# A change to a kernel

A Trainium2 kernel in raw Bass for eight cores. Each change is traced through the code before it is run; then its result is given, and at the end why.

## The inputs

From the reference program:

~~~python
kernel_name = 'mk_recurrent_d1_jaxref_1024_6fef3e'
def setup_inputs(seed: int = 0):
    np.random.seed(seed)
    _w = jnp.asarray
    def _L0_attn_setup():
        import jax, jax.numpy as jnp
        import numpy as np
        DIM = 1024
        NUM_HEADS = 16
        HEAD_DIM = DIM // NUM_HEADS
        EPS = 1e-06
        def _apply_rope(q, k):
            B, N, H, D = q.shape
            half = D // 2
            freqs = 1.0 / 10000 ** (jnp.arange(0, half, dtype=jnp.float32) / half)
            t = jnp.arange(N, dtype=jnp.float32)
            freqs = jnp.outer(t, freqs)
            emb = jnp.concatenate([freqs, freqs], axis=-1)
            cos = jnp.cos(emb)[None, :, None, :]
            sin = jnp.sin(emb)[None, :, None, :]
            def rot(x):
                x1, x2 = (x[..., :half], x[..., half:])
                return jnp.concatenate([-x2, x1], axis=-1)
            return (q * cos + rot(q) * sin, k * cos + rot(k) * sin)
        def _rmsnorm(x, scale):
            var = jnp.mean(jnp.square(x.astype(jnp.float32)), axis=-1, keepdims=True)
            return (x * jax.lax.rsqrt(var + EPS) * scale).astype(x.dtype)
        key = jax.random.key(seed)
        ks = jax.random.split(key, 6)
        B, N = (4, 2048)
        x = jax.random.normal(ks[0], (B, N, DIM), dtype=jnp.float32)
        lim_qkv = float(np.sqrt(6.0 / (DIM + 3 * DIM)))
        w_qkv = jax.random.uniform(ks[1], (DIM, 3 * DIM), jnp.float32, -lim_qkv, lim_qkv)
        q_scale = jnp.ones((HEAD_DIM,), jnp.float32)
        k_scale = jnp.ones((HEAD_DIM,), jnp.float32)
        lim_p = float(np.sqrt(6.0 / (DIM + DIM)))
        w_proj = jax.random.uniform(ks[2], (DIM, DIM), jnp.float32, -lim_p, lim_p)
        b_proj = jnp.zeros((DIM,), jnp.float32)
        return {'x': x, 'w_qkv': w_qkv, 'q_scale': q_scale, 'k_scale': k_scale, 'w_proj': w_proj, 'b_proj': b_proj}
    _L0_attn_in = _L0_attn_setup()
    def _L0_ffn_setup():
        import jax, jax.numpy as jnp
        import numpy as np
        DIM = 1024
        HIDDEN = 3072
        SCALE = 1.0 / 127.0
        def _dequant(w_int, dtype):
            return w_int.astype(dtype) * jnp.asarray(SCALE, dtype)
        key = jax.random.key(seed)
        k_x, k_g, k_u, k_d = jax.random.split(key, 4)
        x = jax.random.normal(k_x, (4, 2048, DIM), dtype=jnp.float32)
        w_gate = jax.random.randint(k_g, (HIDDEN, DIM), -127, 128, dtype=jnp.int32)
        w_up = jax.random.randint(k_u, (HIDDEN, DIM), -127, 128, dtype=jnp.int32)
        w_down = jax.random.randint(k_d, (DIM, HIDDEN), -127, 128, dtype=jnp.int32)
        return {'x': x, 'w_gate': w_gate, 'w_up': w_up, 'w_down': w_down}
    _L0_ffn_in = _L0_ffn_setup()
    _d = {
        "L0_attn_x": _L0_attn_in["x"],
        "L0_attn_w_qkv": _L0_attn_in["w_qkv"],
        "L0_attn_q_scale": _L0_attn_in["q_scale"],
        "L0_attn_k_scale": _L0_attn_in["k_scale"],
        "L0_attn_w_proj": _L0_attn_in["w_proj"],
        "L0_attn_b_proj": _L0_attn_in["b_proj"],
        "L0_ffn_w_gate": _L0_ffn_in["w_gate"],
        "L0_ffn_w_up": _L0_ffn_in["w_up"],
        "L0_ffn_w_down": _L0_ffn_in["w_down"],
    }
    _x0 = _d["L0_attn_x"]
    _d["L0_attn_x"] = jax.random.normal(jax.random.fold_in(jax.random.key(seed), 1), (4, 8192, 1024), dtype=_x0.dtype)
    del _x0
    return _d
~~~

## The kernel

This version passes the check below. Parts that the changes do not touch are left out, as marked.

~~~python
import numpy as np
import concourse.bass as bass
import concourse.mybir as mybir
from concourse.bass_utils import run_bass_kernel_spmd
F32 = mybir.dt.float32
BF16 = mybir.dt.bfloat16
I32 = mybir.dt.int32
AF = mybir.ActivationFunctionType
ALU = mybir.AluOpType
AXX = mybir.AxisListType.X
D = 1024
HD = 64
HID = 3072
NTOT = 8192
NOWN = 4096
TT = 512
NT = NTOT // TT
NTO = NOWN // TT
NC = D // 128
NPAIR = 8
NPG = 4
NQT = NTO
NCH = NTOT // 128
# ... lines 24 to 31 stand in the diff
        self.sem = sem
        self.n = 0
    def up(self, ins):
        ins.then_inc(self.sem, 1)
        self.n += 1
# ... lines 37 to 53 stand in the diff
    def add_load(self, pg, t):
        self.loads.append((pg, t))
        return len(self.loads) - 1
    def add_job(self, pg, t, kind, s):
# ... lines 58 to 65 stand in the diff
            j = self.add_job(0, t, 1, s)
            prep += [("h", j, 0), ("h", j, 1)]
        for pg in range(1, NPG):
            for t in range(NT):
# ... lines 70 to 73 left out
                if t < NTO:
                    q = self.add_job(pg, t, 1, s)
                    prep += [("h", q, 0), ("h", q, 1)]
                prep.append(("v", vn, 1, s))
# ... lines 78 to 150 stand in the diff
                self.last_of_load[self.jobs[s[1]][3]] = s
            elif s[0] == "v":
                self.last_of_load[s[3]] = s
        self.last_job_of_load, self.job_no = {}, {}
        for j, (pg, t, kind, s) in enumerate(self.jobs):
# ... lines 156 to 175 stand in the diff
                if s[2]:
                    post(i + 1, ("ra", s[1]), ("rb", s[1]), ("rc", s[1]), ("rd", s[1]))
            elif s[0] == "b":
                self.act[i + 3].append(("lk", s[1]))
                self.act[i + 4].append(("rk", s[1]))
                post(i + 6, ("re", s[1], 0), ("re", s[1], 1))
            elif s[0] == "v" and s[2]:
# ... lines 183 to 189 stand in the diff
            elif s[0] == "o":
                post(i + 1, ("ox", s[1], s[2]))
        cost = {"nz": 0.85, "na": 0.7, "zr": 0.85, "no": 0.7, "ra": 1.35, "rb": 0.7, "rc": 1.35,
                "rd": 0.7, "re": 0.7, "ww": 1.25, "gy": 0.7, "ox": 0.7}
# ... lines 194 to 207 stand in the diff
                self.dve[i].append(s)
# ... lines 209 to 215 left out
                elif s[0] == "ox":
# ... lines 217 to 235 stand in the diff
                assert seen[("no", Q)] < seen[("ev", "pv", 4 * Q + 8)]
        self.loads_on_sync()
    def loads_on_sync(self):
        sy = self.sync
# ... lines 240 to 244 left out
        for P in range(NPAIR):
# ... lines 246 to 253 left out
            if P:
# ... lines 255 to 263 stand in the diff
            wave[self.at[("u", NHC * (ft - 1) - 1)] + 1].append(("xn", ft))
        for n in range(NHC * NTO):
            wave[f0 - 6 if n < 4 else self.at[("g", n - 4)] + 1].append(("wg", n))
# ... lines 267 to 273 stand in the diff
        for qt in range(NQT):
            Q = NQT * (NPAIR - 1) + qt
# ... lines 276 to 286 left out
def build_program():
# ... lines 288 to 309 left out
    plan = Plan()
    jobs, loads = plan.jobs, plan.loads
    from contextlib import ExitStack
    with ExitStack() as es:
        E = es.enter_context
        def sb(name, cols, dt):
            return E(nc.sbuf_tensor(name, [128, cols], dt))
        onesD = sb("onesD", 128, BF16)
        bones = sb("bones", 128, BF16)
        onesz = sb("onesz", 32, BF16)
# ... lines 320 to 333 left out
        vb = sb("vb", NTOT, BF16)
# ... lines 335 to 338 left out
        def at(byte, cols, dt=BF16):
            n = cols if dt == BF16 else 2 * cols
            o = byte // 2
            assert o + n <= PH
            sl = ph[:, o:o + n]
            return sl if dt == BF16 else sl.bitcast(dt)
        def three(ap, n):
            return ap.rearrange("p (c n) -> p c n", n=n)
        w = [three(at(0, 6144), 768), three(at(12288, 6144), 768)]
# ... lines 348 to 371 stand in the diff
        wp = at(0, NC * D)
        ob = [three(at(24576, 4096), TT), three(at(32768, 4096), TT)]
# ... lines 374 to 385 left out
        pf = [E(nc.psum_tensor("pf0", [128, 512], F32)), E(nc.psum_tensor("pf1", [128, 512], F32))]
        def sbank(k):
            return psc[:, 512 * k:512 * (k + 1)]
        def sem(name):
            return E(nc.semaphore(name))
        def sems(name, n):
            return [sem("%s%d" % (name, k)) for k in range(n)]
        s_con, s_wp, s_x0 = sem("s_con"), sem("s_wp"), sems("s_x0", 4)
        s_xf, s_cs, s_w, s_xp = sems("s_xf", 3), sems("s_cs", 3), sems("s_w", 2), sems("s_xp", 2)
        s_k, s_v, s_q = sems("s_k", 4), sems("s_v", 4), sems("s_q", 8)
        s_xn, s_wg, s_wu, s_wd = sems("s_xn", 2), sems("s_wg", 4), sems("s_wu", 4), sems("s_wd", 2)
        s_ob, s_ox = sems("s_ob", 2), sems("s_ox", 2)
# ... lines 398 to 400 left out
        p_s1, p_s2, p_h, p_b, p_v = (sem(x) for x in ("p_s1", "p_s2", "p_h", "p_b", "p_v"))
        p_s, p_f, p_o = (sem(x) for x in ("p_s", "p_f", "p_o"))
        a_c, a_m, a_ms, a_rstd, a_xb, a_xsq, a_raw, a_sq, a_v, a_rk, a_ln = (
            sem(x) for x in ("a_c", "a_m", "a_ms", "a_rstd", "a_xb", "a_xsq", "a_raw", "a_sq",
                             "a_v", "a_rk", "a_ln"))
        a_exp, a_th, a_ty = (sem(x) for x in ("a_exp", "a_th", "a_ty"))
        v_c, v_con, v_var, v_b, v_ln, v_ro, v_ks = (
            sem(x) for x in ("v_c", "v_con", "v_var", "v_b", "v_ln", "v_ro", "v_ks"))
        v_f, v_o, v_nz, v_ww, v_gy, v_ox, v_ot, q_sq = (
            sem(x) for x in ("v_f", "v_o", "v_nz", "v_ww", "v_gy", "v_ox", "v_ot", "q_sq"))
        NPJ = NT + 1
        def ev(s):
            return plan.event[s] + 1
        def slot(g):
            return ring[:, (g % RING) * 1024:(g % RING) * 1024 + 1024]
# ... lines 416 to 427 left out
        def _(sy):
# ... lines 429 to 499 left out
            sy.wait_ge(p_s2, NT)
# ... lines 501 to 507 stand in the diff
                        if n < NT + 2:
                            sy.wait_ge(p_v, 2 * (n - 1))
                            sy.wait_ge(p_h, 2 * NPJ)
                        else:
                            sy.wait_ge(p_f, ev(plan.last_of_load[n - 2]))
# ... lines 513 to 601 left out
        def _(gp):
# ... lines 603 to 605 left out
            def squares(j, f):
                gp.wait_ge(v_f, ev(("h", j, f)))
                if j - 2 >= NPJ:
                    gp.wait_ge(p_f, ev(("b", j - 2)))
                else:
                    gp.wait_ge(p_b, min(j - 1, NPJ))
                gp.tensor_tensor(out=sq[j % 2][f][:, :], in0=raw[j % 2][f][:, :],
# ... lines 613 to 619 stand in the diff
                        if pg == 2:
                            gp.wait_ge(p_f, ev(plan.last_of_load[NT + NTO - 2]))
                        elif pg == 3:
                            gp.wait_ge(p_f, ev(plan.last_of_load[NT + NTO - 2 + NT]))
# ... lines 624 to 651 left out
                    elif s[0] == "os":
                        Q = s[1]
# ... lines 654 to 657 left out
                    elif s[0] == "gs":
                        ft, dd = divmod(s[1], NC)
                        gp.wait_ge(v_gy, s[1] + 1)
                        gp.dma_start(out=g_scr[ft][:, dd, :], in_=gst[:, :]).then_inc(g_g, 16)
                    elif s[0] == "xs":
                        _, qt, oo = s
                        k = NC * qt + oo
                        gp.wait_ge(v_ot, k + 1)
                        gp.dma_start(out=out_fm[oo * 128:(oo + 1) * 128, qt * TT:(qt + 1) * TT],
# ... lines 667 to 695 stand in the diff
                    te.wait_ge(a_xb, u + 1)
# ... lines 697 to 709 left out
                if u >= 2:
# ... lines 711 to 717 stand in the diff
                    if t == 0:
                        te.wait_ge(s_w[0], 16)
                    for n, j in enumerate(plan.pre_jobs[t]):
                        for f in range(2):
# ... lines 722 to 733 stand in the diff
                if c == 0:
                    te.wait_ge(s_q[qt], 64 * (P + 1))
                if qt == 0 and c % 16 == 0:
                    te.wait_ge(s_k[c // 16], 64 * (P + 1))
# ... lines 738 to 746 left out
            def pv(g):
                Q, c = divmod(g, NCH)
                P, qt = divmod(Q, NQT)
                first, last = g % 16 == 0, g % 16 == 15
                if first:
                    te.wait_ge(v_f, plan.before[("pv", g // 16)])
                    if qt == 0:
                        te.wait_ge(s_v[c // 16], 16 * (P + 1))
                te.wait_ge(a_exp, g + 1)
                pr = slot(g)
                out = pf[plan.bank[("pv", g // 16)]]
                te.matmul(out[0:64, :], vb[:, c * 128:c * 128 + 64], pr[:, 0:512],
                          start=first, stop=last, tile_position=(0, 0))
                i = te.matmul(out[64:128, :], vb[:, c * 128 + 64:(c + 1) * 128],
# ... lines 761 to 817 stand in the diff
            te.wait_ge(a_raw, 2 * NPJ)
            te.wait_ge(a_v, 2 * NT)
# ... lines 820 to 837 stand in the diff
            te.wait_ge(a_exp, NU)
            te.wait_ge(s_wp, 16)
            te.wait_ge(s_ob[qt % 2], 16 * (qt // 2 + 1))
            for oo in range(NC):
                if oo == 6:
                    te.wait_ge(v_f, ev(("pv", NB - 1)))
                elif oo == 7:
                    te.wait_ge(v_f, ev(("z", NB - 1)))
                for dd in range(NPAIR - 1):
                    te.matmul(outs[oo], wp[:, dd * D + oo * 128:dd * D + (oo + 1) * 128],
                              ob[qt % 2][:, dd, :], start=dd == 0, stop=False)
            te.wait_ge(v_o, NPAIR * NQT)
            dd = NPAIR - 1
# ... lines 851 to 855 left out
        def _(sc):
# ... lines 857 to 878 left out
            for u in range(NT + 2):
# ... lines 880 to 901 left out
                if u >= 2:
                    for j in plan.pre_jobs[u - 2]:
                        sc.wait_ge(p_b, j + 1)
                        if j:
                            sc.wait_ge(a_rk, j)
# ... lines 907 to 915 stand in the diff
                    for n, j in enumerate(plan.pre_jobs[t]):
                        for f in range(2):
                            sc.wait_ge(p_h, 2 * j + f + 1)
# ... lines 919 to 925 left out
                        if n == 0:
                            for f in range(2):
# ... lines 928 to 930 left out
                                sc.activation(
                                    out=vst[:, :, 2 * f:2 * f + 2, :],
                                    in_=sbank(4 + f).rearrange("p (c q d) -> p q c d", c=2, q=2),
# ... lines 934 to 940 stand in the diff
                    sc.wait_ge(p_s, g + 1)
                    if g >= RING and (g - RING) % 16 == 0:
                        sc.wait_ge(p_f, ev(("z", (g - RING) // 16)))
                    b = 2 * (g % 3)
                    sc.activation(out=slot(g), in_=psc[:, 512 * b:512 * b + 1024], func=AF.Exp,
                                  bias=cbias[:, 0:1], scale=1.0).then_inc(a_exp, 1)
                for s in plan.act[i]:
                    if s[0] == "lk":
# ... lines 949 to 960 stand in the diff
                        if not ffn:
                            ffn = True
                            sc.preload_act_table_set("exp_and_others")
                            sc.wait_ge(v_ks, len(jobs))
# ... lines 965 to 971 stand in the diff
                        sc.wait_ge(v_f, ev(("d", m, 2)))
# ... lines 973 to 977 left out
        def _(ve):
            tick = Tick(v_c)
# ... lines 980 to 1008 left out
            def rope(j, step):
# ... lines 1010 to 1013 left out
                if step == 0:
# ... lines 1015 to 1017 left out
                    else:
# ... lines 1019 to 1026 stand in the diff
                        out=mm[1][:, :], in0=r1[:, :], scalar=s1, in1=si, op0=ALU.mult,
# ... lines 1028 to 1034 stand in the diff
                                                    in1=c, op0=ALU.mult, op1=ALU.mult))
                    read["m3"] = tick.up(ve.scalar_tensor_tensor(
                        out=mm[3][:, :], in0=r0[:, :], scalar=s0, in1=si, op0=ALU.mult,
# ... lines 1038 to 1044 stand in the diff
                    ve.wait_ge(a_rk, j + 1)
                    ve.wait_ge(v_ro, j + 1)
# ... lines 1047 to 1056 stand in the diff
                if u < NT:
                    ve.wait_ge(p_s2, u + 1)
                    ve.wait_ge(a_ms, u + 1)
                    ve.scalar_tensor_tensor(out=vrow, in0=sbank(1), scalar=1.0 / D, in1=vrow,
                                            op0=ALU.mult, op1=ALU.subtract).then_inc(v_var, 1)
# ... lines 1062 to 1108 left out
            def evict(s):
                ve.wait_ge(p_f, ev(s))
                ps = pf[plan.bank[s]][:, :]
                if s[0] == "h":
# ... lines 1113 to 1116 left out
                    ve.tensor_copy(out=raw[j % 2][f][:, :], in_=ps).then_inc(v_f, 1)
                elif s[0] == "v":
                    _, vn, f, _ = s
                    stored_v(ve, vn)
                    ve.tensor_copy(out=vst[:, :, 2 * f:2 * f + 2, :],
# ... lines 1122 to 1129 stand in the diff
                    if n == 0:
                        ve.wait_ge(v_ks, len(jobs))
# ... lines 1132 to 1140 stand in the diff
                    n = s[1]
                    ve.wait_ge(v_ww, n // 2 + 1)
                    ft, hh = divmod(n, NHC)
# ... lines 1144 to 1179 left out
            def stage(s):
# ... lines 1181 to 1203 left out
                elif s[0] == "no":
                    Q = s[1]
# ... lines 1206 to 1215 left out
                elif s[0] == "ww":
                    n = s[1]
                    ve.wait_ge(a_th, n + 1)
# ... lines 1219 to 1225 stand in the diff
                    ve.wait_ge(a_ty, m + 1)
# ... lines 1227 to 1231 left out
                elif s[0] == "ox":
# ... lines 1233 to 1239 stand in the diff
            for s in (("nz", Q, 0), ("nz", Q, 1), ("na", Q), ("zr", Q, 0), ("zr", Q, 1),
                      ("zr", Q, 2), ("zr", Q, 3), ("no", Q)):
                stage(s)
            outs = [sbank(k) for k in range(6)]
            outs += [pf[plan.bank[(x, NB - 1)]][:, :] for x in ("pv", "z")]
            for oo in range(NC):
                k = NC * (NQT - 1) + oo
                ve.wait_ge(p_o, oo + 1)
                product(k, NQT - 1, oo, outs[oo]).then_inc(v_ox, 1)
                ve.wait_ge(v_ox, oo + 1)
                residual(k, NQT - 1, oo)
    return nc
def _rope_tables(npos):
    half = 32
# ... lines 1254 to 1277 left out
    for pg in range(NPG):
# ... lines 1279 to 1305 left out
    for core in range(8):
# ... lines 1307 to 1312 left out
        in_maps.append(dict(x_t=np.ascontiguousarray(xt), wq_t=wq_t, wp_t=wp_t,
                            b_projt=b_projt, scl4=scl4, sclr=sclr, wg_t=wg_t, wu_t=wu_t,
                            wd_t=wd_t, cs_t=np.ascontiguousarray(c_c)))
    res = run_bass_kernel_spmd(nc, in_maps, core_ids=list(range(8)))
    out = np.empty((B, N, C), dtype=np.float32)
    for core in range(8):
# ... lines 1319 to 1322 left out
~~~

## The check

Each version is built for the chip and then run in the instruction-level simulator with its race detector on. The run must end, and the outputs must be finite and agree with the reference within bounds. A version can fail by a data race, a semaphore race, a deadlock, NaN or inf, wrong values, a read of memory that it has not written, or a refusal by the build. The simulator fills memory that was never written with NaN and refuses most reads of bytes that still belong to an earlier tile.

## Change 1, to the kernel above

~~~diff
--- before.py
+++ after.py
@@ -24,8 +24,10 @@
 NU = NPAIR * NQT * NCH
 NB = NU // 16
 NI = NB * 8
+NL = NI + 8
 RING = 24
 NHC = HID // 128
+NFG = NTO * (2 * NHC + 3 * NC)
 Q127 = float(1.0 / 127.0)
 class Tick:
     def __init__(self, sem):
@@ -37,17 +39,17 @@
         return self.n
     def hold(self, eng):
         eng.wait_ge(self.sem, self.n)
-SLOT = (1, 3, 6, 7)
-PVS = {0: (0, 6), 2: (6, 11), 4: (11, 16)}
+LAG = 6
 class Plan:
     def __init__(self):
         self.jobs = [(0, 0, 0, 0), (0, 0, 1, 0)] + [(0, t, 0, t) for t in range(1, NT)]
         self.loads = [(0, t) for t in range(NT)]
         self.pre_jobs = [[0, 1]] + [[t + 1] for t in range(1, NT)]
-        self.dve = [[] for _ in range(NI + 2)]
-        self.act = [[] for _ in range(NI + 2)]
-        self.pool = [[] for _ in range(NI + 4)]
-        self.sync = [[] for _ in range(NI + 4)]
+        self.pe = [[] for _ in range(NL)]
+        self.dve = [[] for _ in range(NL)]
+        self.act = [[] for _ in range(NL)]
+        self.pool = [[] for _ in range(NL + 2)]
+        self.sync = [[] for _ in range(NL + 2)]
         self.fill()
         self.number()
         self.place()
@@ -58,8 +60,6 @@
         self.jobs.append((pg, t, kind, s))
         return len(self.jobs) - 1
     def fill(self):
-        slots = [2, 3] + [8 * v + 4 + r for v in range(NB) for r in SLOT]
-        slots = [i for i in slots if i < NI + 2]
         prep = []
         for t in range(1, NTO):
             s = self.add_load(0, t)
@@ -78,73 +78,82 @@
         ffn = []
         for ft in range(NTO):
             n0 = NHC * ft
-            ffn += [("g", n0), ("g", n0 + 1)]
+            ffn += [("g", n0 + n) for n in range(4)]
             for n in range(0, NHC, 2):
-                if n + 2 < NHC:
-                    ffn += [("g", n0 + n + 2), ("g", n0 + n + 3)]
+                if n + 4 < NHC:
+                    ffn += [("g", n0 + n + 4), ("g", n0 + n + 5)]
                 ffn += [("u", n0 + n), ("u", n0 + n + 1)]
             for m in range(NC * ft, NC * (ft + 1)):
                 ffn += [("d", m, 0), ("d", m, 1), ("d", m, 2)]
+        outs = {}
+        for qt in range(NQT - 1):
+            w0 = 4 * (NQT * (NPAIR - 1) + qt) + 5
+            per = 2 if qt < NQT - 2 else 3
+            for oo in range(NC):
+                outs.setdefault(w0 + oo // per, []).append(("o", qt, oo))
+        end = 4 * NQT * (NPAIR - 1) + 3
         self.at = {}
-        self.group_at = {}
         due = []
-        def put(i, s):
-            self.at[s] = i
-            self.group_at.setdefault(i, []).append(s)
-        i, todo = 0, list(prep)
-        while todo or due:
-            v, j = divmod(i - 4, 8)
-            ready = [x for x in due if x[0] <= i]
-            if i in slots and todo:
-                s = todo[0]
-                if not (s[0] == "h" and s[1] >= NT + 3 and
-                        self.at.get(("b", s[1] - 2), NI) > i - (4 if s[2] == 0 else 6)):
-                    todo.pop(0)
-                    put(i, s)
+        start = None
+        for v in range(-1, NB):
+            mine = []
+            while prep and len(mine) < 4 and sum(x[0] == "h" for x in mine + prep[:1]) < 4:
+                mine.append(prep.pop(0))
+            if not prep and not mine and not due and start is None:
+                start = v + 1
+            if start is not None and start <= v < end:
+                done = (v - start) * NFG // (end - start)
+                mine = ffn[done:(v + 1 - start) * NFG // (end - start)]
+            mine += outs.get(v, [])
+            self.part(v, mine, due)
+    def part(self, v, groups, due):
+        i0 = 8 * v + LAG
+        steps = []
+        if v >= 0:
+            steps = [(("pv", v), k, 16) for k in range(16)] + [(("z", v), k, 8) for k in range(8)]
+        for s in groups:
+            steps += [(s, k, 8) for k in range(8)]
+        total, k = len(steps), 0
+        for r in range(8):
+            i = i0 + r
+            upto = total * (r + 1) // 8
+            if v < 0:
+                upto = 0 if r < 4 else total * (r - 3) // 4
+            elif r < 4:
+                upto = max(upto, 6 * (r + 1))
+            else:
+                upto = max(upto, 24 + (total - 24) * (r - 3) // 4 if total < 48 else upto)
+            while k < upto:
+                s, n, of = steps[k]
+                self.pe[i].append((s, n))
+                if n == of - 1:
+                    self.at[s] = i
                     if s[0] == "h" and s[2]:
                         due.append((i + 3, ("b", s[1])))
-            if j in (5, 7) and v >= 0 and ready:
-                put(i, due.pop(0)[1])
-            i += 1
-        start = i + 8
-        out0 = 8 * (4 * ((NPAIR - 1) * NQT + 1) + 1) + 4
-        free = [x for x in slots if start <= x < out0 - 16]
-        assert len(free) >= len(ffn), (len(free), len(ffn))
-        for n, s in enumerate(ffn):
-            put(free[n * len(free) // len(ffn)], s)
-        for qt in range(NQT - 1):
-            first = 8 * (4 * ((NPAIR - 1) * NQT + qt + 1) + 1) + 4
-            free = [x for x in slots if x >= first and x not in self.group_at]
-            for oo in range(NC):
-                put(free[oo], ("o", qt, oo))
+                k += 1
+            if v >= 0 and due and due[0][0] <= i:
+                s = due.pop(0)[1]
+                self.pe[i] += [(s, 0), (s, 1)]
+                self.at[s] = i
     def number(self):
+        steps = {"pv": 16, "b": 2}
         self.event, self.bank, self.before = {}, {}, {}
-        last = [0, 0]
-        left = [-2, -1]
+        last, left = [0, 0], [-2, -1]
         held = None
-        n = 0
-        for i in range(NI + 2):
-            v, j = divmod(i - 4, 8)
-            if j == 0 and v >= 0:
-                held = 0 if left[0] < left[1] else 1
-                self.bank[("pv", v)] = held
-                self.before[("pv", v)] = last[held]
-            todo = list(self.group_at.get(i, []))
-            if j == 4 and v >= 0:
-                todo.insert(0, ("pv", v))
-            elif j == 5 and v >= 0:
-                todo.insert(0, ("z", v))
-            for s in todo:
-                self.event[s] = len(self.event)
-                if s[0] == "pv":
-                    b, held = held, None
-                else:
+        for i in range(NL):
+            for s, k in self.pe[i]:
+                if k == 0:
                     b = 1 - held if held is not None else (0 if left[0] < left[1] else 1)
-                    self.bank[s] = b
-                    self.before[s] = last[b]
-                last[b] = len(self.event)
-                left[b] = n
-                n += 1
+                    self.bank[s], self.before[s] = b, last[b]
+                    if s[0] != "b":
+                        held = b
+                if k == steps.get(s[0], 8) - 1:
+                    b = self.bank[s]
+                    left[b] = len(self.event)
+                    self.event[s] = len(self.event)
+                    last[b] = len(self.event)
+                    if s[0] != "b":
+                        held = None
         self.last_of_load = {}
         for s in self.event:
             if s[0] == "h":
@@ -156,20 +165,16 @@
             self.job_no[(pg, t, kind)] = j
             self.last_job_of_load[s] = j
     def place(self):
-        ready = [[] for _ in range(NI + 12)]
+        ready = [[] for _ in range(NL + 12)]
         def post(i, *items):
-            ready[min(i, NI + 1)].extend(items)
+            ready[min(i, NL - 1)].extend(items)
         for s in self.event:
-            if s[0] == "pv":
-                i = 8 * s[1] + 8
-            elif s[0] == "z":
-                i = 8 * s[1] + 9
+            i = self.at[s]
+            if s[0] == "z":
                 if s[1] % 4 == 3 and s[1] < NB - 1:
                     Q = s[1] // 4
                     post(i + 1, ("nz", Q, 0), ("nz", Q, 1), ("na", Q), ("zr", Q, 0),
                          ("zr", Q, 1), ("zr", Q, 2), ("zr", Q, 3), ("no", Q))
-            else:
-                i = self.at[s]
             self.dve[i].append(("ev",) + s)
             if s[0] == "h":
                 self.pool[i + 1].append(("sq", s[1], s[2]))
@@ -183,7 +188,8 @@
                 self.pool[i + 1].append(("vs", s[1]))
             elif s[0] == "g" and s[1] % 2:
                 self.act[i + 2].append(("th", s[1] // 2))
-                post(i + 4, ("ww", s[1] // 2))
+                n = s[1] // 2
+                post(max(i + 4, self.at[("u", 2 * n - 3)] if n > 1 else 0), ("ww", n))
             elif s[0] == "d" and s[2] == 2:
                 self.act[i + 2].append(("ty", s[1]))
                 post(i + 4, ("gy", s[1]))
@@ -194,14 +200,14 @@
         queue, later = [], []
         self.done = {}
         room = 0.0
-        for i in range(NI + 2):
+        for i in range(NL):
             queue += [s for s in ready[i] if s[0] not in ("zr", "no")]
             later += [s for s in ready[i] if s[0] in ("zr", "no")]
             room = 2.1 + min(0.0, room) - 0.75 * len(self.dve[i])
             while queue or later:
                 first = queue or later
                 c = cost[first[0][0]]
-                if room < 0.5 * c and i <= NI:
+                if room < 0.5 * c and i < NL - 1:
                     break
                 s = first.pop(0)
                 room -= c
@@ -217,19 +223,23 @@
                     self.pool[i + 1].append(("xs", s[1], s[2]))
         assert not queue and not later
         seen = {}
-        for i in range(NI + 2):
+        for i in range(NL):
             for k, s in enumerate(self.dve[i]):
                 seen[s] = (i, k)
         for s in self.at:
             e = seen[("ev",) + s]
             if s[0] == "u":
                 assert seen[("ww", s[1] // 2)] < e
+                if s[1] % 2 and s[1] + 3 < NFG and ("ww", s[1] // 2 + 2) in seen:
+                    assert e < seen[("ww", s[1] // 2 + 2)]
             elif s[0] == "h" and s[1] >= NT + 3:
                 assert seen[("rd", s[1] - 2)] < e
-            elif s[0] == "b" and s[1] >= NT + 3:
-                assert seen[("re", s[1] - 2, 1)] < seen[("ra", s[1])]
-            elif s[0] == "g" and s[1] >= 4:
-                assert seen[("ww", s[1] // 2 - 2)] < e
+            elif s[0] == "b":
+                if s[1] >= NT + 4:
+                    assert seen[("re", s[1] - 3, 1)] < seen[("ra", s[1])]
+                assert seen[("rd", s[1])] < seen[("re", s[1], 0)]
+            elif s[0] == "g" and s[1] >= 6:
+                assert seen[("ww", s[1] // 2 - 3)] < e
         for Q in range(NPAIR * NQT - 1):
             assert seen[("na", Q)] < seen[("ev", "z", 4 * Q + 4)]
             if Q < NPAIR * NQT - 2:
@@ -255,9 +265,9 @@
                 for c4 in range(4):
                     g = NCH * (NQT * P - 1) + 16 * c4 + 15
                     sy[g // 2 + 1].append(("kb", P, c4))
-                    sy[8 * (g // 16) + 9].append(("vb", P, c4))
+                    sy[self.at[("pv", g // 16)] + 1].append(("vb", P, c4))
         f0 = self.at[("g", 0)]
-        wave = [[] for _ in range(NI + 4)]
+        wave = [[] for _ in range(NL + 2)]
         wave[f0 - 6] += [("xn", 0)]
         wave[f0 + 4] += [("xn", 1)]
         for ft in range(2, NTO):
@@ -267,7 +277,7 @@
             wave[f0 - 6 if n < 4 else self.at[("u", n - 4)] + 1].append(("wu", n))
         for m in range(NC * NTO):
             wave[f0 + 8 if m < 2 else self.at[("d", m - 2, 2)] + 1].append(("wd", m))
-        for i in range(NI + 4):
+        for i in range(NL + 2):
             sy[i] += wave[i]
         end = self.at[("d", NC * NTO - 1, 2)]
         sy[self.at[("u", NHC * NTO - 1)] + 1].append(("wp",))
@@ -348,24 +358,25 @@
         xp = [three(at(24576, 4096), TT), three(at(32768, 4096), TT)]
         cs = [at(40960 + 4096 * k, 1024, F32) for k in range(3)]
         mm = [at(53248 + 2048 * k, TT, F32) for k in range(4)]
-        oo_ = [[at(61440 + 4096 * k + 2048 * f, TT, F32) for f in range(2)] for k in range(2)]
+        oo_ = [[at((61440, 65536, 96256)[k] + 2048 * f, TT, F32) for f in range(2)]
+               for k in range(3)]
         raw = [[at(69632 + 4096 * k + 2048 * f, TT, F32) for f in range(2)] for k in range(2)]
         sq = [[at(77824 + 2048 * k + 1024 * f, TT) for f in range(2)] for k in range(2)]
-        ssum = at(81920, TT, F32)
-        lnk = at(83968, TT, F32)
-        rstdk = at(86016, TT, F32)
-        kst = three(at(88064, 2 * TT), TT)
-        vst = at(90112, 2 * TT).rearrange("p (q c d) -> p q c d", q=2, c=4)
+        ssum = [at(81920 + 2048 * k, TT, F32) for k in range(2)]
+        rstdk = [at(86016 + 2048 * k, TT, F32) for k in range(2)]
+        lnk = at(90112, TT, F32)
+        kst = three(at(92160, 2 * TT), TT)
+        vst = at(94208, 2 * TT).rearrange("p (q c d) -> p q c d", q=2, c=4)
         xnf = [three(at(0, 4096), TT), three(at(24576, 4096), TT)]
         wgb = [at(8192 + 2048 * k, D) for k in range(4)]
         wub = [at(16384 + 2048 * k, D) for k in range(4)]
-        wdb = [at(32768, HID), at(38912 + 45056, HID)]
+        wdb = [at(32768, HID), at(38912 + 49152, HID)]
         h0 = 38912
         hb = [at(h0 + 1024 * k, TT) for k in range(NHC)]
-        gc = [at(h0 + 24576 + 4096 * k, 2 * TT, F32) for k in range(2)]
-        th = at(h0 + 32768, 2 * TT, F32)
-        ww = [at(h0 + 36864 + 4096 * k, 2 * TT, F32) for k in range(2)]
-        y0 = h0 + 45056 + 6144
+        gc = [at(h0 + 24576 + 4096 * k, 2 * TT, F32) for k in range(3)]
+        th = at(h0 + 36864, 2 * TT, F32)
+        ww = [at(h0 + 40960 + 4096 * k, 2 * TT, F32) for k in range(2)]
+        y0 = h0 + 49152 + 6144
         yb = [at(y0, TT, F32), at(y0 + 2048, TT, F32)]
         ty = at(y0 + 4096, TT, F32)
         gst = at(y0 + 6144, TT)
@@ -501,7 +512,7 @@
             stored_v(sy, NT)
             for c4 in range(4):
                 load_v(0, c4)
-            for i in range(NI + 4):
+            for i in range(NL + 2):
                 for s in plan.sync[i]:
                     if s[0] == "xp":
                         n = s[1]
@@ -613,7 +624,7 @@
                                  in1=raw[j % 2][f][:, :], op=ALU.mult).then_inc(q_sq, 1)
             gp.wait_ge(s_x0[3], 16)
             load_w(0)
-            for i in range(NI + 4):
+            for i in range(NL + 2):
                 for s in plan.pool[i]:
                     if s[0] == "wq":
                         pg = s[1]
@@ -667,29 +678,26 @@
                                      in_=ou[k % 2][:, :]).then_inc(g_out[k % 2], 16)
         @block.tensor
         def _(te):
-            def halves(j, f, out, ready):
+            def halves(j, f, out, c):
                 pg, t, kind, s = jobs[j]
                 o = 256 * kind + 128 * f
-                for c in range(NC):
-                    i = te.matmul(out, w[pg % 2][:, c, o:o + 128], xp[s % 2][:, c, :],
-                                  start=c == 0, stop=c == NC - 1)
-                i.then_inc(ready, 1)
-            def sums(j, out, ready):
-                if j < NPJ:
-                    te.wait_ge(a_sq, 2 * (j + 1))
-                else:
-                    te.wait_ge(q_sq, 2 * (j + 1 - NPJ))
-                te.matmul(out, bones[:, :], sq[j % 2][0][:, :], start=True, stop=False)
-                te.matmul(out, bones[:, :], sq[j % 2][1][:, :], start=False, stop=True
-                          ).then_inc(ready, 1)
-            def values(pg, s, half, out, ready):
-                for tc in range(2):
-                    k = 2 * half + tc
-                    for c in range(NC):
-                        i = te.matmul(out[:, 256 * tc:256 * (tc + 1)],
-                                      xp[s % 2][:, c, 128 * k:128 * (k + 1)],
-                                      w[pg % 2][:, c, 512:768], start=c == 0, stop=c == NC - 1)
-                i.then_inc(ready, 1)
+                return te.matmul(out, w[pg % 2][:, c, o:o + 128], xp[s % 2][:, c, :],
+                                 start=c == 0, stop=c == NC - 1)
+            def sums(j, out, k):
+                if k == 0:
+                    if j < NPJ:
+                        te.wait_ge(a_sq, 2 * (j + 1))
+                    else:
+                        te.wait_ge(q_sq, 2 * (j + 1 - NPJ))
+                return te.matmul(out, bones[:, :], sq[j % 2][k][:, :], start=k == 0, stop=k == 1)
+            def values(pg, s, half, out, k):
+                tc, c0 = divmod(2 * k, NC)
+                r = 2 * half + tc
+                for c in (c0, c0 + 1):
+                    i = te.matmul(out[:, 256 * tc:256 * (tc + 1)],
+                                  xp[s % 2][:, c, 128 * r:128 * (r + 1)],
+                                  w[pg % 2][:, c, 512:768], start=c == 0, stop=c == NC - 1)
+                return i
             te.wait_ge(v_con, 1)
             for u in range(NT + 2):
                 if u < NT:
@@ -711,7 +719,8 @@
                     for j in plan.pre_jobs[u - 2]:
                         if j:
                             te.wait_ge(a_ln, j)
-                        sums(j, pf[0][:, :], p_b)
+                        sums(j, pf[0][:, :], 0)
+                        sums(j, pf[0][:, :], 1).then_inc(p_b, 1)
                 if 1 <= u <= NT:
                     t = u - 1
                     te.wait_ge(v_ln, u)
@@ -722,12 +731,16 @@
                             if j:
                                 te.wait_ge(a_raw, 2 * (j - 1) + f + 1)
                                 te.wait_ge(a_sq, 2 * (j - 1) + f + 1)
-                            halves(j, f, sbank(2 + f), p_h)
+                            for c in range(NC):
+                                k = halves(j, f, sbank(2 + f), c)
+                            k.then_inc(p_h, 1)
                         if n == 0:
                             for f in range(2):
                                 if t:
                                     te.wait_ge(a_v, 2 * (t - 1) + f + 1)
-                                values(0, t, f, sbank(4 + f), p_v)
+                                for c in range(NC):
+                                    k = values(0, t, f, sbank(4 + f), c)
+                                k.then_inc(p_v, 1)
             def scores(g):
                 Q, c = divmod(g, NCH)
                 P, qt = divmod(Q, NQT)
@@ -761,57 +774,58 @@
                               pr[:, 512:1024], start=first, stop=last, tile_position=(0, 64))
                 if last:
                     i.then_inc(p_f, 1)
-            def zsum(v):
-                te.wait_ge(v_f, plan.before[("z", v)])
+            def zsum(v, k):
+                if k == 0:
+                    te.wait_ge(v_f, plan.before[("z", v)])
+                    te.wait_ge(a_exp, 16 * v + 16)
                 out = pf[plan.bank[("z", v)]]
-                for k in range(8):
-                    pr = [slot(16 * v + 2 * k), slot(16 * v + 2 * k + 1)]
-                    for q in range(4):
-                        hh, odd = divmod(q, 2)
-                        i = te.matmul(out[32 * q:32 * (q + 1), :], onesz[:, :],
-                                      pr[odd][:, 512 * hh:512 * (hh + 1)], start=k == 0,
-                                      stop=k == 7, tile_position=(0, 32 * q))
-                i.then_inc(p_f, 1)
-            def group(s):
-                te.wait_ge(v_f, plan.before[s])
+                pr = [slot(16 * v + 2 * k), slot(16 * v + 2 * k + 1)]
+                for q in range(4):
+                    hh, odd = divmod(q, 2)
+                    i = te.matmul(out[32 * q:32 * (q + 1), :], onesz[:, :],
+                                  pr[odd][:, 512 * hh:512 * (hh + 1)], start=k == 0,
+                                  stop=k == 7, tile_position=(0, 32 * q))
+                if k == 7:
+                    i.then_inc(p_f, 1)
+            def group(s, k):
                 out = pf[plan.bank[s]][:, :]
+                last = k == 7
+                if k == 0:
+                    te.wait_ge(v_f, plan.before[s])
                 if s[0] in ("h", "v"):
                     pg, t, kind, n = jobs[s[1]] if s[0] == "h" else (s[1] // NT, 0, 0, s[3])
-                    te.wait_ge(s_xp[n % 2], 16 * ((n - NT) // 2 + 1))
-                    te.wait_ge(s_w[pg % 2], 16 * (pg // 2 + 1))
-                    if s[0] == "h":
-                        halves(s[1], s[2], out, p_f)
-                    else:
-                        values(pg, n, s[2], out, p_f)
+                    if k == 0:
+                        te.wait_ge(s_xp[n % 2], 16 * ((n - NT) // 2 + 1))
+                        te.wait_ge(s_w[pg % 2], 16 * (pg // 2 + 1))
+                    i = halves(s[1], s[2], out, k) if s[0] == "h" else values(pg, n, s[2], out, k)
                 elif s[0] == "b":
-                    sums(s[1], out, p_f)
+                    i = sums(s[1], out, k)
+                    last = k == 1
                 elif s[0] in ("g", "u"):
                     n = s[1]
                     ft = n // NHC
                     wt, sw = (wgb, s_wg) if s[0] == "g" else (wub, s_wu)
-                    te.wait_ge(s_xn[ft % 2], 16 * (ft // 2 + 1))
-                    te.wait_ge(sw[n % 4], 16 * (n // 4 + 1))
-                    for c in range(NC):
-                        i = te.matmul(out, wt[n % 4][:, c * 128:(c + 1) * 128],
-                                      xnf[ft % 2][:, c, :], start=c == 0, stop=c == NC - 1)
-                    i.then_inc(p_f, 1)
+                    if k == 0:
+                        te.wait_ge(s_xn[ft % 2], 16 * (ft // 2 + 1))
+                        te.wait_ge(sw[n % 4], 16 * (n // 4 + 1))
+                    i = te.matmul(out, wt[n % 4][:, k * 128:(k + 1) * 128], xnf[ft % 2][:, k, :],
+                                  start=k == 0, stop=last)
                 elif s[0] == "d":
                     _, m, part = s
-                    te.wait_ge(s_wd[m % 2], 16 * (m // 2 + 1))
-                    te.wait_ge(v_f, ev(("u", NHC * (m // NC) + 8 * part + 7)))
-                    for k in range(8):
-                        hh = 8 * part + k
-                        i = te.matmul(out, wdb[m % 2][:, hh * 128:(hh + 1) * 128],
-                                      hb[hh][:, :], start=k == 0, stop=k == 7)
-                    i.then_inc(p_f, 1)
+                    hh = 8 * part + k
+                    if k == 0:
+                        te.wait_ge(s_wd[m % 2], 16 * (m // 2 + 1))
+                        te.wait_ge(v_f, ev(("u", NHC * (m // NC) + 8 * part + 7)))
+                    i = te.matmul(out, wdb[m % 2][:, hh * 128:(hh + 1) * 128], hb[hh][:, :],
+                                  start=k == 0, stop=last)
                 elif s[0] == "o":
                     _, qt, oo = s
-                    te.wait_ge(s_wp, 16)
-                    te.wait_ge(s_ob[qt % 2], 16 * (qt // 2 + 1))
-                    for dd in range(NPAIR):
-                        i = te.matmul(out,
-                                      wp[:, dd * D + oo * 128:dd * D + (oo + 1) * 128],
-                                      ob[qt % 2][:, dd, :], start=dd == 0, stop=dd == NPAIR - 1)
+                    if k == 0:
+                        te.wait_ge(s_wp, 16)
+                        te.wait_ge(s_ob[qt % 2], 16 * (qt // 2 + 1))
+                    i = te.matmul(out, wp[:, k * D + oo * 128:k * D + (oo + 1) * 128],
+                                  ob[qt % 2][:, k, :], start=k == 0, stop=last)
+                if last:
                     i.then_inc(p_f, 1)
             te.wait_ge(a_ms, NT)
             te.wait_ge(v_var, NT)
@@ -820,18 +834,17 @@
             scores(0)
             scores(1)
             te.wait_ge(a_ln, NPJ)
-            for i in range(NI + 2):
+            for i in range(NL):
                 for g in (2 * i + 2, 2 * i + 3):
                     if g < NU:
                         scores(g)
-                v, j = divmod(i - 4, 8)
-                if j in PVS and v >= 0:
-                    for k in range(*PVS[j]):
-                        pv(16 * v + k)
-                elif j == 5 and v >= 0:
-                    zsum(v)
-                for s in plan.group_at.get(i, ()):
-                    group(s)
+                for s, k in plan.pe[i]:
+                    if s[0] == "pv":
+                        pv(16 * s[1] + k)
+                    elif s[0] == "z":
+                        zsum(s[1], k)
+                    else:
+                        group(s, k)
             qt = NQT - 1
             outs = [sbank(k) for k in range(6)]
             outs += [pf[plan.bank[(x, NB - 1)]][:, :] for x in ("pv", "z")]
@@ -907,9 +920,9 @@
                         sc.activation(out=lnk[:, :], in_=pf[0][:, :], func=AF.Ln,
                                       bias=eps6[:, 0:1], scale=1.0 / HD).then_inc(a_ln, 1)
                         sc.wait_ge(a_ln, j + 1)
-                        if j:
-                            sc.wait_ge(v_ks, j)
-                        sc.activation(out=rstdk[:, :], in_=lnk[:, :], func=AF.Exp, scale=-0.5
+                        if j > 1:
+                            sc.wait_ge(v_ks, j - 1)
+                        sc.activation(out=rstdk[j % 2][:, :], in_=lnk[:, :], func=AF.Exp, scale=-0.5
                                       ).then_inc(a_rk, 1)
                 if 1 <= u <= NT:
                     t = u - 1
@@ -934,7 +947,7 @@
                                     func=AF.Copy).then_inc(a_v, 1)
             sc.wait_ge(v_ln, NT)
             ffn = False
-            for i in range(NI + 2):
+            for i in range(NL):
                 for g in (2 * i, 2 * i + 1):
                     if g >= NU:
                         break
@@ -949,12 +962,12 @@
                         j = s[1]
                         sc.wait_ge(v_f, ev(("b", j)))
                         sc.wait_ge(a_rk, j)
-                        sc.activation(out=lnk[:, :], in_=ssum[:, :], func=AF.Ln).then_inc(a_ln, 1)
+                        sc.activation(out=lnk[:, :], in_=ssum[j % 2][:, :], func=AF.Ln).then_inc(a_ln, 1)
                     elif s[0] == "rk":
                         j = s[1]
                         sc.wait_ge(a_ln, j + 1)
-                        sc.wait_ge(v_ks, j)
-                        sc.activation(out=rstdk[:, :], in_=lnk[:, :], func=AF.Exp, scale=-0.5
+                        sc.wait_ge(v_ks, j - 1)
+                        sc.activation(out=rstdk[j % 2][:, :], in_=lnk[:, :], func=AF.Exp, scale=-0.5
                                       ).then_inc(a_rk, 1)
                     elif s[0] == "th":
                         n = s[1]
@@ -965,7 +978,7 @@
                         sc.wait_ge(v_f, ev(("g", 2 * n + 1)))
                         if n:
                             sc.wait_ge(v_ww, n)
-                        sc.activation(out=th[:, :], in_=gc[n % 2][:, :], func=AF.Tanh
+                        sc.activation(out=th[:, :], in_=gc[n % 3][:, :], func=AF.Tanh
                                       ).then_inc(a_th, 1)
                     elif s[0] == "ty":
                         m = s[1]
@@ -1019,8 +1032,8 @@
                         ve.wait_ge(v_f, ev(("h", j, 1)))
                     if j:
                         ve.wait_ge(v_ro, j)
-                    if j > 1:
-                        ve.wait_ge(v_ks, j - 1)
+                    if j > 2:
+                        ve.wait_ge(v_ks, j - 2)
                     tick.up(ve.scalar_tensor_tensor(out=mm[0][:, :], in0=r0[:, :], scalar=s0,
                                                     in1=c, op0=ALU.mult, op1=ALU.mult))
                     read["m1"] = tick.up(ve.scalar_tensor_tensor(
@@ -1028,7 +1041,7 @@
                         op1=ALU.mult))
                 elif step == 1:
                     ve.wait_ge(v_c, read["m1"])
-                    tick.up(ve.tensor_tensor(out=oo_[j % 2][0][:, :], in0=mm[0][:, :],
+                    tick.up(ve.tensor_tensor(out=oo_[j % 3][0][:, :], in0=mm[0][:, :],
                                              in1=mm[1][:, :], op=ALU.subtract))
                 elif step == 2:
                     tick.up(ve.scalar_tensor_tensor(out=mm[2][:, :], in0=r1[:, :], scalar=s1,
@@ -1038,7 +1051,7 @@
                         op1=ALU.mult))
                 else:
                     ve.wait_ge(v_c, read["m3"])
-                    ve.tensor_tensor(out=oo_[j % 2][1][:, :], in0=mm[2][:, :], in1=mm[3][:, :],
+                    ve.tensor_tensor(out=oo_[j % 3][1][:, :], in0=mm[2][:, :], in1=mm[3][:, :],
                                      op=ALU.add).then_inc(v_ro, 1)
             def rms(j, half):
                 if half == 0:
@@ -1047,10 +1060,10 @@
                     if j:
                         stored(ve, j)
                     read["k0"] = tick.up(ve.tensor_tensor(
-                        out=kst[:, 0, :], in0=oo_[j % 2][0][:, :], in1=rstdk[:, :], op=ALU.mult))
+                        out=kst[:, 0, :], in0=oo_[j % 3][0][:, :], in1=rstdk[j % 2][:, :], op=ALU.mult))
                 else:
                     ve.wait_ge(v_c, read["k0"])
-                    ve.tensor_tensor(out=kst[:, 1, :], in0=oo_[j % 2][1][:, :], in1=rstdk[:, :],
+                    ve.tensor_tensor(out=kst[:, 1, :], in0=oo_[j % 3][1][:, :], in1=rstdk[j % 2][:, :],
                                      op=ALU.mult).then_inc(v_ks, 1)
             for u in range(NT + 2):
                 todo = plan.pre_jobs[u - 2] if u >= 2 else []
@@ -1122,8 +1135,8 @@
                                    in_=ps.rearrange("p (c q d) -> p q c d", c=2, q=2)
                                    ).then_inc(v_f, 1)
                 elif s[0] == "b":
-                    ve.wait_ge(a_ln, s[1])
-                    ve.tensor_scalar(out=ssum[:, :], in0=ps, scalar1=1.0 / HD, scalar2=1e-6,
+                    ve.wait_ge(a_ln, s[1] - 1)
+                    ve.tensor_scalar(out=ssum[s[1] % 2][:, :], in0=ps, scalar1=1.0 / HD, scalar2=1e-6,
                                      op0=ALU.mult, op1=ALU.add).then_inc(v_f, 1)
                 elif s[0] == "g":
                     n = s[1]
@@ -1132,9 +1145,9 @@
                         stored(ve, len(jobs))
                         stored_v(ve, NT * NPG)
                         ve.wait_ge(a_rk, len(jobs))
-                    if n >= 4:
-                        ve.wait_ge(v_ww, n // 2 - 1)
-                    ve.tensor_scalar(out=gc[n // 2 % 2][:, n % 2 * TT:(n % 2 + 1) * TT], in0=ps,
+                    if n >= 6:
+                        ve.wait_ge(v_ww, n // 2 - 2)
+                    ve.tensor_scalar(out=gc[n // 2 % 3][:, n % 2 * TT:(n % 2 + 1) * TT], in0=ps,
                                      scalar1=0.5 * Q127, scalar2=None, op0=ALU.mult
                                      ).then_inc(v_f, 1)
                 elif s[0] == "u":
@@ -1219,7 +1232,7 @@
                     if n >= 2:
                         ve.wait_ge(v_f, ev(("u", 2 * n - 3)))
                     ve.scalar_tensor_tensor(out=ww[n % 2][:, :], in0=th[:, :], scalar=1.0,
-                                            in1=gc[n % 2][:, :], op0=ALU.add, op1=ALU.mult
+                                            in1=gc[n % 3][:, :], op0=ALU.add, op1=ALU.mult
                                             ).then_inc(v_ww, 1)
                 elif s[0] == "gy":
                     m = s[1]
@@ -1233,7 +1246,7 @@
                     _, qt, oo = s
                     ve.wait_ge(v_f, ev(("o", qt, oo)))
                     residual(NC * qt + oo, qt, oo)
-            for i in range(NI + 2):
+            for i in range(NL):
                 for s in plan.dve[i]:
                     stage(s)
             Q = NPAIR * NQT - 1
~~~

### Trace

1. The diff, in order.
   - Constants: `NL = NI + 8` and `NFG`. `SLOT` and `PVS` go; `LAG = 6` comes.
   - `fill`/`part`: per-window lists `pe[i]` of (group, step), mixing pv, z, FFN, projection and `("o", qt, oo)` groups. `number`: banks `pf0`/`pf1` and v_f thresholds.
   - `place`, asserts, sync: lengths, a `ww` post time, the `vb` time.
   - Buffers: `oo_`, `gc` become three deep; `ssum`, `rstdk` two deep; `lnk`, `kst`, `vst`, `wdb[1]`, `th`, `ww`, `y0` move.
   - PE: `halves`, `sums`, `values`, `zsum`, `group` issue one step per call, with waits at k == 0 and the increment on the last step.
   - ACT/DVE: indices and waits for the deeper buffers.

2. Window layout. `part(v)` covers i = 8v+6 .. 8v+13. The largest index is 8·255+13 = NI+5, below NL = NI+8. For v = -1, steps start only at r = 4, so i ≥ 2 and no negative index is written. For r < 4, `max(upto, 6 * (r + 1))` finishes the 24 pv and z steps by r = 3, i = 8v+9.

3. Does the exp ring deadlock? Exp g = 24+16m waits for z(m), which ends at PE iteration 8m+9. Scores run at most three ahead of exp: score 27+16m is issued at i = 12+8m, after z(m). `zsum` at k == 0 also gains `te.wait_ge(a_exp, 16 * v + 16)`, so every `slot` it reads is written. Closed.

4. Split groups and has_written. `values` uses `divmod(2*k, NC)`: k = 0..3 gives tc 0, k = 4..7 gives tc 1. The second start clears bits but not data (the Trainium skill's PSUM page), and tc 0 is finished by then. `b` can fall inside another group, and `b = 1 - held` sends it to the other bank. Closed.

5. Deeper buffers.
   - `oo_[j%3]` was last read by rms(j-3); rope waits `v_ks >= j-2`.
   - `rstdk[j%2]`: reader rms(j-2), wait `v_ks >= j-1`.
   - `ssum[j%2]`: reader lk(j-2), wait `a_ln >= j-1`.
   - `gc[m%3]`: reader ww(m-3), wait `v_ww >= m-2`.
   - `ww[n%2]`: last reader u(2n-3), and that wait is kept.
   All counts match.

6. Addresses. gc is 63488..75776, th to 79872, ww to 88064, wdb[1] to 94208, yb from 94208, gst to 101376. `oo_[2]` at 96256..100352 lies under yb and ty, which belong to the FFN; the first g eviction waits `v_ks >= len(jobs)`, both stores and `a_rk`. wdb[1] still covers lnk, kst and one rstdk. `PH` is in a left-out line, so the total cannot be formed.

7. Can ACT `th` and DVE `ww` block each other? At a start such as g0..g3, g1 and g3 can end two iterations apart. th(1) then stands at the same index as the post of ww(0), g1+4. DVE runs evictions of that index first, and those need exps already issued before th at that index. A slip of ww by one index would matter, but the affected indices are r = 0 or 1 of a window, which have no pv or z eviction and leave room for 1.25. No certain cycle is found.

8. Output groups. `w0 = 4 * (NQT * (NPAIR - 1) + qt) + 5`. For qt = 0, w0 = 229, two groups per window, windows 229..232. For qt = 5, w0 = 249, windows 249..252. For qt = 6, w0 = 253 and `per = 3`: oo = 0..2 in window 253, 3..5 in 254, and 6, 7 in 255. NB = 256, so window 255 is the last one. Previously `first` for qt = 6 was 8·253+4, and its eight slots lay in windows 253 and 254.

9. Event order in window 255: `steps` puts pv 255 and z 255 first, then o(6,6) and o(6,7). Banks by `number`: call pv 255's bank X. After pv, `left[X]` is the newest, so z 255 takes the other bank Y. After z, X is older, so o(6,6) takes X; then Y is older, so o(6,7) takes Y. No `b` remains then. So o(6,6) reuses pv 255's bank and o(6,7) reuses z 255's bank, after both.

10. Who reuses these banks next? The final projection: `outs += [pf[plan.bank[(x, NB - 1)]][:, :] for x in ("pv", "z")]`, so outs[6] = X and outs[7] = Y. The waits are unchanged: at oo == 6 `te.wait_ge(v_f, ev(("pv", NB - 1)))`, at oo == 7 `te.wait_ge(v_f, ev(("z", NB - 1)))`. With e = event[pv 255], they ask for v_f ≥ e+1 and e+2. The evictions of o(6,6) and o(6,7) raise v_f to e+3 and e+4. Neither is waited for.

11. Does another wait order them? Before the loop PE has:
   - `te.wait_ge(a_exp, NU)`: the last exp does not depend on the evictions of o(6,6) or o(6,7).
   - `te.wait_ge(s_wp, 16)`: wp is needed already by o(0,0).
   - `te.wait_ge(s_ob[1], 64)`: the load of qt = 7 reuses `ob[1]`, whose earlier reader is qt = 5. Its sync lines are left out, but nothing printed ties it to qt = 6's last evictions.
   `te.wait_ge(v_o, NPAIR * NQT)` comes only after the loop over dd 0..6 has written all eight outputs. The `group` call's own `before` wait protects o groups, but the final loop does not use it.

12. Is there a conflicting access? DVE's evict does `ve.wait_ge(p_f, ev(s))` and takes `ps = pf[plan.bank[s]]`, an operand on the PSUM bank; o(6,6)'s output must leave PSUM through that eviction. PE's matmul for oo = 6 with `start=dd == 0` overwrites all of X. PE program order covers the earlier matmul write only, not DVE's read. The 42 matmuls for oo 0..5 give time, but time is not an ordering. The same pair exists on Y for oo = 7. A TensorE write and a VectorE read in one bank and quadrant is also the collision the Trainium skill's PSUM page warns of.

13. Remaining spot: `vb` reload time follows `at[pv]+1`, and its next use is four windows later. The list index is in range. Closed.

14. Forecast. The fault with a full chain is at the tail: moving o(6,6) and o(6,7) into window 255 makes them the last users of both pf banks, while the final projection still waits only for pv 255 and z 255. PE's overwrite and DVE's read are then unordered on every schedule, and the race detector should report it. The unseen `PH` is a lesser possibility, a refusal at build.

Verdict before the run: it fails with a data race (chance of passing: 8 in 100).

### Result

The version failed with a data race.

~~~text
PsumBankConflict: PSUM bank conflict (core 0): PE WRITE(pf1) and the earlier DVE READ(pf1) both use PSUM bank 7, partitions 0-31, and nothing orders them: the earlier instruction is DVE instruction #3169 and engine PE is only synchronized with DVE instructions through #3168.
Prior Instruction I-67853 : DVE TensorScalarPtr out=[dt.float32@ph_set+22528:[[25600, 128], [1, 512]]] in=[dt.float32@pf1_set:[[512, 128], [1, 512]], dt.float32@bpt_set+6:[[8, 128], [1, 1]], dt.bfloat16@ph_set+39936:[[51200, 128], [1, 512]]] op0=AluOpType.add reverse0=False op1=AluOpType.mult reverse1=False apply_transpose=False is_tensor_scalar_addr=False is_scalar_tensor_tensor=True is_tensor_tensor_scan=False negate_second_output=False  update:S[v_f]++1
Current Instruction I-49191 :  PE Matmult out=[dt.float32@pf1_set:[[512, 128], [1, 512]]] in=[dt.bfloat16@ph_set+16384:[[51200, 128], [1, 512]], dt.bfloat16@ph_set+768:[[51200, 128], [1, 128]]] start_tensor_calc=True stop_tensor_calc=False tile_size=(128, 128) tile_position=(0, 0) 
~~~

## Trying a fix

Steps 9 to 12 found this fault. DVE #3169, with `bpt_set+6`, is the eviction of o(6,6) from `pf1`; PE instruction I-49191 is the tail's `oo` = 6, `dd` = 0 write, synchronized only through #3168. Both pf waits must name o(6,6) and o(6,7).

~~~diff
--- before.py
+++ after.py
@@ -854,7 +854,7 @@
             for oo in range(NC):
                 if oo == 6:
-                    te.wait_ge(v_f, ev(("pv", NB - 1)))
+                    te.wait_ge(v_f, ev(("o", NQT - 2, NC - 2)))
                 elif oo == 7:
-                    te.wait_ge(v_f, ev(("z", NB - 1)))
+                    te.wait_ge(v_f, ev(("o", NQT - 2, NC - 1)))
                 for dd in range(NPAIR - 1):
                     te.matmul(outs[oo], wp[:, dd * D + oo * 128:dd * D + (oo + 1) * 128],
~~~

The new thresholds are e+3 and e+4, later than the pv and z evictions they replace, so each bank has been read before the tail overwrites it. PE issued both groups earlier, so the evictions can finish without the tail and no cycle appears. No space or count changes. The remaining risk is a fault hidden in the last DVE stages or in left-out lines; the run had already come as far as the tail, which makes one unlikely. Chance of passing: 88 in 100.

The patched version passed the check.

The run confirms that the two later waits close the reported pair; the patched version was not run on a chip. The patch cures the fault and gives up no part of the change, only the overlap of the tail's writes for `oo` = 6 and 7 with the evictions from their own banks. The try's "must name" is too strong: one wait for o(6,7) at `oo == 6` would cover both banks. The `oo == 7` wait was not tested alone.

## Why change 1 failed

The rule is the message's: two engines used one PSUM bank and nothing ordered them. Before the change, qt = 6's outputs took windows 253 and 254, so pv 255 and z 255 were the banks' last users and the old waits covered them. A chip is exposed too: the Trainium skill's PSUM page says hardware does not arbitrate such an overlap, so a collision or an overwritten read depends on timing (not run).

The trace in hindsight. The forecast was right. Steps 9 and 10, which hold, decided it.

Step 1 calls `pe[i]` a per-window list. It is one list per iteration, eight to a window, as step 2 uses it.

Step 12's second pair, oo = 7 on the other bank, was reported by no run; the patched version orders it too, by waiting for e+4.

Step 6's open `PH` is settled by the message: a row of 51200 bf16 elements is 102400 bytes, above `gst`'s end at 101376.

Step 7 ended without proof, and the window in which the FFN groups start depends on `prep` lines that are left out; the patched version keeps that schedule, so the simulator met no deadlock there. Step 3's three-score lead and step 11's `ob` loads also rest on left-out lines.

To carry over. When a change moves work groups in a schedule that shares PSUM banks, recompute the last user of each bank and check that something orders the epilogue's write after that user's eviction, not only after that of the group that used to be last.
